# Two-layer graph network over transposed adjacency tiles: a hand-synchronised five-engine program with ring buffers, layer-norm side work and a second pass over the remaining tiles

A Trainium2 kernel in raw Bass, reviewed for correctness before it was run.

## The reference

~~~python
import numpy as np
import jax
import jax.numpy as jnp
def _softmax(x, axis=-1):
    return jax.nn.softmax(x, axis=axis)
def _gelu(x):
    return jax.nn.gelu(x, approximate=True)
def _silu(x):
    return jax.nn.silu(x)
def _sigmoid(x):
    return jax.nn.sigmoid(x)
def _layernorm(x, axis=-1, eps=1e-05):
    m = jnp.mean(x, axis=axis, keepdims=True)
    v = jnp.var(x, axis=axis, keepdims=True)
    return (x - m) / jnp.sqrt(v + eps)
def _scatter_add(tgt, idx, src, axis=0):
    return tgt.at[idx].add(src)
def _segment_sum(src, seg, n):
    return jax.ops.segment_sum(src, seg, n)
kernel_name = 'mk_adj_preln_d2_adj_r2_4e5a16'
def setup_inputs(seed: int=0):
    np.random.seed(seed)
    _w = jnp.asarray
    def _rec_inputs():
        import jax
        import jax.numpy as jnp
        _gk = jax.random.key(seed)
        x = -0.000929 + 1 * jax.random.normal(jax.random.fold_in(_gk, 1), (8192, 128), jnp.float32)
        _w = (1.0 + jnp.arange(8192, dtype=jnp.float32)) ** (-0.5)
        _w = _w / _w.mean()
        _pij = jnp.clip(0.000488281 * _w[:, None] * _w[None, :], 0.0, 1.0)
        _a = jax.random.uniform(jax.random.fold_in(_gk, 2), (8192, 8192)) < _pij
        _a = jnp.logical_or(_a, jnp.eye(8192, dtype=bool))
        _af = _a.astype(jnp.float32)
        _af = _af * jax.random.uniform(jax.random.fold_in(_gk, 3), (8192, 8192), jnp.float32, 0.05, 1)
        adj = _af
        return (x, adj)
    x, adj = _rec_inputs()
    def _L0_gnn_setup():
        import jax, jax.numpy as jnp
        import numpy as np
        CUTOFF = 0.5
        key = jax.random.key(seed)
        k_z, k_d, k_w, k_mu, k_sg = jax.random.split(key, 5)
        N, D_IN, D_OUT = (4096, 128, 128)
        z = jax.random.normal(k_z, (N, D_IN), dtype=jnp.float32)
        dist_matrix = jax.random.uniform(k_d, (N, N), dtype=jnp.float32)
        W = jax.random.normal(k_w, (D_IN, D_OUT), dtype=jnp.float32)
        B = jnp.zeros((D_OUT,), dtype=jnp.float32)
        mu = jax.random.normal(k_mu, (1,), dtype=jnp.float32)
        sigma = jax.random.normal(k_sg, (1,), dtype=jnp.float32)
        return {'z': z, 'dist_matrix': dist_matrix, 'W': W, 'B': B, 'mu': mu, 'sigma': sigma}
    _L0_gnn_all = _L0_gnn_setup()
    _L0_gnn_in = {k: v for k, v in _L0_gnn_all.items() if k in ('W', 'B', 'mu', 'sigma')}
    del _L0_gnn_all
    def _L1_gnn_setup():
        import jax, jax.numpy as jnp
        import numpy as np
        N = 4096
        C_IN = 128
        C_OUT = 128
        key = jax.random.key(seed)
        k1, k2, k3, k4 = jax.random.split(key, 4)
        x = jax.random.normal(k1, (N, C_IN), dtype=jnp.float32)
        adj = jax.random.uniform(k2, (N, N), dtype=jnp.float32)
        mask = jax.random.uniform(k3, (N, N), dtype=jnp.float32)
        W = jax.random.normal(k4, (C_OUT, C_IN), dtype=jnp.float32) * (1.0 / np.sqrt(C_IN))
        return {'x': x, 'adj': adj, 'mask': mask, 'W': W}
    _L1_gnn_all = _L1_gnn_setup()
    _L1_gnn_in = {k: v for k, v in _L1_gnn_all.items() if k in ('W',)}
    del _L1_gnn_all
    return {'x': x, 'adj': adj, 'L0_gnn_W': _L0_gnn_in['W'], 'L0_gnn_B': _L0_gnn_in['B'], 'L0_gnn_mu': _L0_gnn_in['mu'], 'L0_gnn_sigma': _L0_gnn_in['sigma'], 'L1_gnn_W': _L1_gnn_in['W']}
def reference(x, adj, L0_gnn_W, L0_gnn_B, L0_gnn_mu, L0_gnn_sigma, L1_gnn_W):
    import jax
    import jax.numpy as jnp
    def _L0_gnn_ref(z, dist_matrix, W, B, mu, sigma):
        import jax, jax.numpy as jnp
        import numpy as np
        CUTOFF = 0.5
        N = dist_matrix.shape[0]
        h = z @ W + B
        mask = (dist_matrix < CUTOFF) & ~jnp.eye(N, dtype=bool)
        r = jnp.where(mask, dist_matrix, 1.0)
        sens = jnp.exp(-(1.0 / r - 1.0 / mu[0]) ** 2 / (2.0 * sigma[0] ** 2))
        S = jnp.where(mask, sens, 0.0)
        return S @ h
    def _L1_gnn_ref(x, adj, mask, W):
        import jax, jax.numpy as jnp
        import numpy as np
        N = 4096
        C_IN = 128
        C_OUT = 128
        n = adj.shape[0]
        adj_eff = adj * mask + jnp.eye(n, dtype=adj.dtype)
        h = jnp.einsum('nc,oc->no', x, W)
        return jnp.matmul(adj_eff, h)
    h = jnp.maximum(_layernorm(x, axis=-1), 0.0)
    x = x + _L0_gnn_ref(h, adj, L0_gnn_W, L0_gnn_B, L0_gnn_mu, L0_gnn_sigma)
    h = jnp.maximum(_layernorm(x, axis=-1), 0.0)
    x = x + _L1_gnn_ref(h, adj, adj, L1_gnn_W)
    return x
_drawn_inputs = setup_inputs
def setup_inputs(seed=0):
    import zlib
    import numpy as np
    out = dict(_drawn_inputs(seed))
    spreads = {'L0_gnn_B': (0.0, 0.8)}
    factors = {'L0_gnn_W': 7.581}
    for name, (base, spread) in spreads.items():
        noise = np.random.default_rng([zlib.crc32(name.encode()), seed]).standard_normal(out[name].shape)
        drawn = base * np.exp(spread * noise) if base else spread * noise
        out[name] = jnp.asarray(drawn.astype(out[name].dtype))
    for name, factor in factors.items():
        out[name] = (out[name] * factor).astype(out[name].dtype)
    return out
~~~

## The kernel

A first version; none has passed the check yet.

The kernel computes both layers in transposed form. It streams 512×512 adjacency tiles through a four-slot ring, and DVE and ACT turn each tile into sensitivities (mask, Ln, Exp, square, Exp) that PE multiplies with `h1`. While one chunk's first layer runs, the previous chunk is normalised and projected into `h2`. Tiles whose `h2` is already known also feed the second layer through Pool squares, so they are not loaded twice. A second phase squares the remaining tiles on ACT, adds the identity on Pool and finishes against partial sums kept in `acc_dram`. All ordering is by explicit semaphores, with register loops for the repeated chunks.

~~~python
from contextlib import ExitStack
import concourse.bass as bass
from concourse import mybir
ALU = mybir.AluOpType
ACT = mybir.ActivationFunctionType
F32 = mybir.dt.float32
P = 128
D = 128
N = 8192
CHUNK = 512
NC = N // CHUNK
G = CHUNK // P
TILE = G * CHUNK
GROUP = 4
NG = NC // GROUP
A_RING = 4
S_RING = 8
Q_RING = 2
DIAG = CHUNK + P
LN_EPS = 1e-5
CUTOFF = 0.5
TINY = 2.0 ** -60
def order_of(s):
    with_l2, without = iter(range(GROUP * s)), iter(range(GROUP * s, NC))
    n = GROUP * s
    return [next(with_l2) if (i + 1) * n // NC > i * n // NC else next(without) for i in range(NC)]
ORDER = [order_of(s) for s in range(NG)]
L2_BASE = [sum(GROUP * GROUP * r for r in range(s)) for s in range(NG + 1)]
L2_RANK = [[sum(J < GROUP * s for J in ORDER[s][:i]) for i in range(NC + 1)] for s in range(NG)]
PH1 = NC * NC
PH2_N = [NC - GROUP * s for s in range(NG)]
PH2_BASE = [GROUP * sum(PH2_N[:s]) for s in range(NG)]
def l2_before(s, c, i):
    return L2_BASE[s] + (c - GROUP * s) * (GROUP * s) + L2_RANK[s][i]
def l2_before_back(s, c, i, back):
    if i >= back:
        return l2_before(s, c, i - back)
    if isinstance(c, int):
        return l2_before((c - 1) // GROUP, c - 1, i - back + NC) if c else 0
    return l2_before(s, c - 1, i - back + NC)
def ph2_before(s, c, k):
    return PH2_BASE[s] + (c - GROUP * s) * PH2_N[s] + k
def phase1_chunks(eng, body):
    for s in range(NG):
        if s:
            body(s, GROUP * s)
        with eng.Fori(GROUP * s + 1, GROUP * (s + 1)) as c:
            body(s, c)
def phase2_pairs(eng, body, pair0_apart=True, last_apart=False):
    for s in range(NG):
        lo, hi = GROUP * s, GROUP * (s + 1)
        if (s == 0 and pair0_apart) or (s == NG - 1 and last_apart):
            for c in range(lo, hi, 2):
                body(s, c)
        else:
            with eng.Fori(lo // 2, hi // 2) as half:
                body(s, half * 2)
def gnn_program(nc, xT, adjT, W0, B0, mu, sigma, W1T, outT):
    with ExitStack() as ctx:
        def sb(name, shape):
            return ctx.enter_context(nc.sbuf_tensor(name, shape, F32))
        def bank(name):
            return ctx.enter_context(nc.psum_tensor(name, [P, CHUNK], F32))
        def sem(name):
            return ctx.enter_context(nc.semaphore(name))
        acc_dram = nc.dram_tensor("acc_dram", [D, N], F32).ap()
        a_ring = sb("a_ring", [P, A_RING * TILE + CHUNK])
        s_ring = sb("s_ring", [P, S_RING * TILE + CHUNK])
        q_ring = sb("q_ring", [P, Q_RING * TILE])
        h1 = sb("h1", [P, NC * G, D])
        h2 = sb("h2", [P, NC * G, D])
        x_buf = [sb(f"x_buf{n}", [D, CHUNK]) for n in range(2)]
        centred_buf = [sb(f"centred_buf{n}", [D, CHUNK]) for n in range(3)]
        square_buf = [sb(f"square_buf{n}", [D, CHUNK]) for n in range(2)]
        rstd_buf = [sb(f"rstd_buf{n}", [D, CHUNK]) for n in range(2)]
        normed_buf = [sb(f"normed_buf{n}", [D, CHUNK]) for n in range(2)]
        acc_buf = square_buf[1]
        acc_in = rstd_buf
        out_buf = normed_buf
        bias_rows = sb("bias_rows", [P, D])
        w0 = sb("w0", [D, D])
        w1 = sb("w1", [D, D])
        mean_of = sb("mean_of", [D, D])
        eye_strip = sb("eye_strip", [P, (2 * GROUP - 1) * P])
        small = sb("small", [P, 16])
        mu_c, sigma_c, inv_mu, neg_2c, var2, inv_var2, neg_k, c_sq, exp_bias, tiny_c, eps_c = (
            small[:, n:n + 1] for n in range(11))
        p_l1 = bank("p_l1")
        p_l2 = [bank("p_l2a"), bank("p_l2b")]
        p_stat = [bank("p_stat0"), bank("p_stat1")]
        p_proj = [bank("p_proj0"), bank("p_proj1")]
        a_loaded = [sem(f"a_loaded{n}") for n in range(A_RING)]
        x_loaded = [sem("x_loaded0"), sem("x_loaded1")]
        weights_loaded = sem("weights_loaded")
        params_loaded = sem("params_loaded")
        param_step = sem("param_step")
        strip_zeroed = sem("strip_zeroed")
        strip_ready = sem("strip_ready")
        diag_marked = sem("diag_marked")
        premasked = sem("premasked")
        ln_done = sem("ln_done")
        recip_done = sem("recip_done")
        squared = sem("squared")
        sens_done = sem("sens_done")
        s_used = sem("s_used")
        q_ready = sem("q_ready")
        q_used = sem("q_used")
        x1_added = sem("x1_added")
        acc_added = sem("acc_added")
        acc_stored = sem("acc_stored")
        mean_done = sem("mean_done")
        centred = sem("centred")
        dev_squared = sem("dev_squared")
        var_done = sem("var_done")
        log_var_done = sem("log_var_done")
        rstd_done = sem("rstd_done")
        normed = sem("normed")
        projected = sem("projected")
        h_ready = sem("h_ready")
        sq2_ready = sem("sq2_ready")
        eye_added = sem("eye_added")
        final_done = sem("final_done")
        acc_loaded = [sem("acc_loaded0"), sem("acc_loaded1")]
        out_stored = [sem("out_stored0"), sem("out_stored1")]
        def a_tile(slot):
            return a_ring[:, slot * TILE:(slot + 1) * TILE]
        def s_tile(slot):
            return s_ring[:, slot * TILE:(slot + 1) * TILE]
        def q_tile(slot):
            return q_ring[:, slot * TILE:(slot + 1) * TILE]
        def diagonal(ring, slot):
            v = ring[:, slot * TILE:slot * TILE + G * DIAG]
            return v.rearrange("p (g n) -> p g n", g=G)[:, :, 0:P]
        def eye_if_diagonal(J, c, s):
            first = (GROUP - 1 + J - GROUP * s) * P - (c - GROUP * s) * P
            return eye_strip[:, bass.ds(first, P)].unsqueeze(1).to_broadcast([P, G, P])
        def adj_tile(c, J):
            return adjT[bass.ds(c * NC + J, 1), :, :].rearrange("t p n -> p (t n)")
        def columns(dram, c):
            return dram[:, bass.ds(c * CHUNK, CHUNK)]
        block = ctx.enter_context(nc.Block())
        @block.sync
        def _(sp):
            def load_tile(s, c, i):
                J, t = ORDER[s][i], c * NC + i
                if not (isinstance(c, int) and t < A_RING):
                    sp.wait_ge(premasked, t - A_RING + 1)
                    n = l2_before_back(s, c, i, A_RING - 1)
                    if not (isinstance(n, int) and n == 0):
                        sp.wait_ge(q_ready, n)
                sp.dma_start(a_tile(i % A_RING), adj_tile(c, J)).then_inc(a_loaded[i % A_RING], 16)
            def load_x(n):
                if n >= 2:
                    sp.wait_ge(centred, n - 1)
                sp.dma_start(x_buf[n % 2][:, :], columns(xT, n)).then_inc(x_loaded[n % 2], 16)
            load_x(0)
            sp.dma_start(mu_c, mu.partition_broadcast(P)).then_inc(params_loaded, 16)
            sp.dma_start(sigma_c, sigma.partition_broadcast(P)).then_inc(params_loaded, 16)
            load_tile(0, 0, 0)
            sp.dma_start(w0[:, :], W0).then_inc(weights_loaded, 16)
            sp.dma_start(w1[:, :], W1T).then_inc(weights_loaded, 16)
            sp.dma_start(bias_rows[:, :], B0.partition_broadcast(P)).then_inc(weights_loaded, 16)
            load_x(1)
            for i in range(1, NC):
                load_tile(0, 0, i)
                if 2 <= i:
                    load_x(i)
            def chunk(s, c):
                for i in range(NC):
                    load_tile(s, c, i)
                    if i == 3:
                        sp.wait_ge(centred, c + NC - 1)
                        sp.dma_start(x_buf[0][:, :], columns(xT, c - 1)).then_inc(x_loaded[0], 16)
                    if i == 9:
                        sp.wait_ge(acc_added, c)
                        sp.dma_start(columns(acc_dram, c - 1), acc_buf[:, :]).then_inc(acc_stored, 16)
            phase1_chunks(sp, chunk)
            def load_tile2(s, c, k):
                n = ph2_before(s, c, k)
                if isinstance(n, int) and n < A_RING:
                    sp.wait_ge(premasked, PH1 + n - A_RING + 1)
                    sp.wait_ge(q_ready, l2_before(NG - 1, NC - 1, NC + n - A_RING + 1))
                else:
                    sp.wait_ge(sq2_ready, n - A_RING + 1)
                sp.dma_start(a_tile(k % A_RING), adj_tile(c, GROUP * s + k)).then_inc(
                    a_loaded[k % A_RING], 16)
            def pair(s, c0):
                for c in (c0, c0 + 1):
                    for k in range(PH2_N[s]):
                        load_tile2(s, c, k)
                        if c is c0 and isinstance(c0, int) and c0 == 0:
                            if k == 3:
                                sp.wait_ge(centred, 2 * NC - 1)
                                sp.dma_start(x_buf[0][:, :], columns(xT, NC - 1)).then_inc(
                                    x_loaded[0], 16)
                            if k == 9:
                                sp.wait_ge(acc_added, NC)
                                sp.dma_start(columns(acc_dram, NC - 1), acc_buf[:, :]).then_inc(
                                    acc_stored, 16)
            phase2_pairs(sp, pair)
        @block.tensor
        def _(pe):
            def l1(s, c, i):
                J, t = ORDER[s][i], c * NC + i
                if isinstance(c, int) and c == 0:
                    pe.wait_ge(h_ready, J + 1)
                elif i == 0:
                    pe.wait_ge(x1_added, c)
                pe.wait_ge(sens_done, t + 1)
                for g in range(G):
                    last = pe.matmul(p_l1[:, :], h1[:, J * G + g, :],
                                     s_tile(i % S_RING)[:, g * CHUNK:(g + 1) * CHUNK],
                                     start=(i == 0 and g == 0), stop=(i == NC - 1 and g == G - 1))
                last.then_inc(s_used, 1)
            def l2(s, c, i):
                J, r = ORDER[s][i], L2_RANK[s][i]
                if r == 0:
                    pe.wait_ge(acc_added, c)
                pe.wait_ge(h_ready, NC + J + 1)
                pe.wait_ge(q_ready, l2_before(s, c, i) + 1)
                for g in range(G):
                    last = pe.matmul(p_l2[0][:, :], h2[:, J * G + g, :],
                                     q_tile(r % Q_RING)[:, g * CHUNK:(g + 1) * CHUNK],
                                     start=(r == 0 and g == 0),
                                     stop=(r == GROUP * s - 1 and g == G - 1))
                last.then_inc(q_used, 1)
            def mean(n, b):
                if not (isinstance(n, int) and n < 2):
                    pe.wait_ge(rstd_done, n if b is None else n - 1)
                b = b or 0
                pe.matmul(p_stat[b][:, :], mean_of[:, :], x_buf[b][:, :], start=True,
                          stop=True).then_inc(mean_done, 1)
            def variance(n, b):
                pe.wait_ge(dev_squared, n + 1)
                pe.matmul(p_stat[b][:, :], mean_of[:, :], square_buf[b][:, :], start=True,
                          stop=True).then_inc(var_done, 1)
            def project(n, b, w, apart):
                pe.wait_ge(normed, n + 1)
                if not (isinstance(n, int) and n < 2):
                    pe.wait_ge(h_ready, n - 1 if apart else n)
                for g in range(G):
                    last = pe.matmul(p_proj[b][:, g * P:(g + 1) * P],
                                     normed_buf[b][:, g * P:(g + 1) * P], w[:, :],
                                     start=True, stop=True)
                last.then_inc(projected, 1)
            pe.wait_ge(param_step, 2)
            for m in range(NC):
                pe.wait_ge(x_loaded[m % 2], 16 * (m // 2 + 1))
                mean(m, m % 2)
                if m >= 3:
                    l1(0, 0, m - 3)
                variance(m, m % 2)
                if m == 2:
                    pe.wait_ge(weights_loaded, 48)
                if m >= 2:
                    project(m - 2, m % 2, w0, True)
            l1(0, 0, NC - 3)
            project(NC - 2, 0, w0, True)
            l1(0, 0, NC - 2)
            project(NC - 1, 1, w0, True)
            l1(0, 0, NC - 1)
            def chunk(s, c):
                for i in range(NC):
                    l1(s, c, i)
                    if i == 0:
                        mean(c + NC - 1, None)
                    if ORDER[s][i] < GROUP * s:
                        l2(s, c, i)
                    if i == 3:
                        variance(c + NC - 1, 0)
                    if i == 6:
                        project(c + NC - 1, 0, w1, False)
            phase1_chunks(pe, chunk)
            def l2_rest(s, c, par, k):
                J, n = GROUP * s + k, ph2_before(s, c, k)
                if isinstance(c, int) and c == 0:
                    pe.wait_ge(h_ready, NC + J + 1)
                if k < GROUP:
                    pe.wait_ge(eye_added, c * GROUP + k + 1)
                else:
                    pe.wait_ge(sq2_ready, n + 1)
                slot = (par * PH2_N[s] + k) % S_RING
                for g in range(G):
                    last = pe.matmul(p_l2[1 - par][:, :], h2[:, J * G + g, :],
                                     s_tile(slot)[:, g * CHUNK:(g + 1) * CHUNK],
                                     start=(k == 0 and g == 0),
                                     stop=(k == PH2_N[s] - 1 and g == G - 1))
                last.then_inc(s_used, 1)
            def pair(s, c0):
                for par in range(2):
                    c = c0 + par
                    if isinstance(c, int) and c == 1:
                        pe.wait_ge(acc_added, NC)
                    if not (isinstance(c, int) and c < 2):
                        pe.wait_ge(final_done, c - 1)
                    for k in range(PH2_N[s]):
                        l2_rest(s, c, par, k)
                        if isinstance(c, int) and c == 0:
                            if k == 0:
                                pe.wait_ge(x1_added, NC)
                                mean(2 * NC - 1, None)
                            if k == 3:
                                variance(2 * NC - 1, 0)
                            if k == 6:
                                project(2 * NC - 1, 0, w1, False)
            phase2_pairs(pe, pair)
        @block.vector
        def _(dve):
            steps = [0]
            def small_step(instruction):
                steps[0] += 1
                instruction.then_inc(param_step, 1)
                dve.wait_ge(param_step, steps[0])
            dve.memset(eye_strip[:, :], 0.0).then_inc(strip_zeroed, 1)
            small_step(dve.memset(tiny_c, TINY))
            small_step(dve.memset(mean_of[:, :], 1.0 / D))
            small_step(dve.memset(eps_c, LN_EPS))
            dve.wait_ge(params_loaded, 32)
            small_step(dve.reciprocal(inv_mu, mu_c))
            small_step(dve.tensor_scalar(neg_2c, inv_mu, -2.0, None, ALU.mult))
            small_step(dve.tensor_tensor(var2, sigma_c, sigma_c, ALU.mult))
            small_step(dve.tensor_scalar(var2, var2, 2.0, None, ALU.mult))
            small_step(dve.reciprocal(inv_var2, var2))
            small_step(dve.tensor_scalar(neg_k, inv_var2, -1.0, None, ALU.mult))
            small_step(dve.tensor_tensor(c_sq, inv_mu, inv_mu, ALU.mult))
            small_step(dve.tensor_tensor(exp_bias, c_sq, neg_k, ALU.mult))
            dve.wait_ge(strip_ready, 1)
            def premask(s, c, i):
                J, t = ORDER[s][i], c * NC + i
                dve.wait_ge(a_loaded[i % A_RING], 16 * (c * (NC // A_RING) + i // A_RING + 1))
                if GROUP * s <= J < GROUP * (s + 1):
                    d = diagonal(a_ring, i % A_RING)
                    dve.tensor_tensor(d, d, eye_if_diagonal(J, c, s), ALU.add).then_inc(diag_marked, 1)
                    dve.wait_ge(diag_marked, c * GROUP + J - GROUP * s + 1)
                if not (isinstance(c, int) and t < S_RING):
                    dve.wait_ge(s_used, t - S_RING + 1)
                dve.scalar_tensor_tensor(out=s_tile(i % S_RING), in0=a_tile(i % A_RING), scalar=CUTOFF,
                                         in1=a_tile(i % A_RING), op0=ALU.is_lt,
                                         op1=ALU.mult).then_inc(premasked, 1)
            def square(t, slot):
                dve.wait_ge(recip_done, t + 1)
                v = s_tile(slot)
                dve.scalar_tensor_tensor(out=v, in0=v, scalar=neg_2c, in1=v, op0=ALU.add,
                                         op1=ALU.mult).then_inc(squared, 1)
            def centre(n, b, cb):
                dve.wait_ge(mean_done, n + 1)
                dve.tensor_tensor(centred_buf[cb][:, :], x_buf[b][:, :], p_stat[b][:, :],
                                  ALU.subtract).then_inc(centred, 1)
            def norm_relu(n, b, cb, apart):
                dve.wait_ge(rstd_done, n + 1)
                if not (isinstance(n, int) and n < 2):
                    dve.wait_ge(projected, n - 1 if apart else n)
                dve.scalar_tensor_tensor(out=normed_buf[b][:, :], in0=centred_buf[cb][:, :], scalar=0.0,
                                         in1=rstd_buf[b][:, :], op0=ALU.max,
                                         op1=ALU.mult).then_inc(normed, 1)
            def keep_h1(n):
                dve.wait_ge(projected, n + 1)
                if n == 0:
                    dve.wait_ge(weights_loaded, 48)
                dve.tensor_tensor(h1[:, n * G:(n + 1) * G, :],
                                  p_proj[n % 2][:, :].rearrange("p (g n) -> p g n", g=G),
                                  bias_rows[:, :].unsqueeze(1).to_broadcast([P, G, D]),
                                  ALU.add).then_inc(h_ready, 1)
            def keep_h2(c):
                dve.wait_ge(projected, c + NC + 1)
                dve.tensor_copy(h2[:, bass.ds(c * G, G), :],
                                p_proj[0][:, :].rearrange("p (g n) -> p g n", g=G)).then_inc(h_ready, 1)
            def add_x1(c):
                dve.wait_ge(s_used, (c + 1) * NC)
                dve.wait_ge(x_loaded[0], 16 * (c + NC // 2 + 1))
                dve.tensor_tensor(x_buf[0][:, :], p_l1[:, :], x_buf[0][:, :],
                                  ALU.add).then_inc(x1_added, 1)
            def add_acc(s, c, l2_tiles):
                dve.wait_ge(x1_added, c + 1)
                if not (isinstance(c, int) and c == 0):
                    dve.wait_ge(acc_stored, 16 * c)
                if s == 0:
                    dve.tensor_copy(acc_buf[:, :], x_buf[0][:, :]).then_inc(acc_added, 1)
                else:
                    dve.wait_ge(q_used, l2_tiles)
                    dve.tensor_tensor(acc_buf[:, :], p_l2[0][:, :], x_buf[0][:, :],
                                      ALU.add).then_inc(acc_added, 1)
            for i in range(NC):
                premask(0, 0, i)
                centre(i, i % 2, i % 3)
                if i >= 2:
                    square(i - 2, (i - 2) % S_RING)
                    norm_relu(i - 2, i % 2, (i - 2) % 3, True)
                if i >= 3:
                    keep_h1(i - 3)
            norm_relu(NC - 2, 0, (NC - 2) % 3, True)
            keep_h1(NC - 3)
            norm_relu(NC - 1, 1, (NC - 1) % 3, True)
            keep_h1(NC - 2)
            keep_h1(NC - 1)
            def chunk(s, c):
                before = (c - 1) // GROUP if isinstance(c, int) else s
                for i in range(NC):
                    premask(s, c, i)
                    if i == 3:
                        add_x1(c - 1)
                    square(c * NC + i - 2, (i - 2) % S_RING)
                    if i == 4:
                        add_acc(before, c - 1, l2_before(s, c, 0))
                    if i == 5:
                        centre(c + NC - 1, 0, 0)
                    if i == 9:
                        norm_relu(c + NC - 1, 0, 0, False)
                    if i == 11:
                        keep_h2(c - 1)
            phase1_chunks(dve, chunk)
            square(PH1 - 2, (NC - 2) % S_RING)
            square(PH1 - 1, (NC - 1) % S_RING)
            add_x1(NC - 1)
            add_acc(NG - 1, NC - 1, L2_BASE[NG])
            centre(2 * NC - 1, 0, 0)
            norm_relu(2 * NC - 1, 0, 0, False)
            keep_h2(NC - 1)
            def finish(s, c, c0, par):
                dve.wait_ge(s_used, PH1 + ph2_before(s, c, PH2_N[s]))
                dve.wait_ge(acc_loaded[par], 8 * c0 + 16)
                if not (isinstance(c0, int) and c0 == 0):
                    dve.wait_ge(out_stored[par], 8 * c0)
                dve.tensor_tensor(out_buf[par][:, :], p_l2[1 - par][:, :], acc_in[par][:, :],
                                  ALU.add).then_inc(final_done, 1)
            def pair(s, c0):
                for par in range(2):
                    finish(s, c0 + par, c0, par)
            phase2_pairs(dve, pair)
        @block.scalar
        def _(act):
            act.preload_act_table_set("natural_log_exp_and_others")
            act.wait_ge(param_step, 3)
            def log(c, i):
                act.wait_ge(premasked, c * NC + i + 1)
                v = s_tile(i % S_RING)
                act.activation(v, v, ACT.Ln, bias=tiny_c).then_inc(ln_done, 1)
            def reciprocal(t, slot):
                act.wait_ge(ln_done, t + 1)
                v = s_tile(slot)
                act.activation(v, v, ACT.Exp, scale=-1.0).then_inc(recip_done, 1)
            def sensitivity(t, slot):
                act.wait_ge(squared, t + 1)
                v = s_tile(slot)
                act.activation(v, v, ACT.Exp, bias=exp_bias, scale=neg_k).then_inc(sens_done, 1)
            def rstd(n, b, apart):
                act.wait_ge(var_done, n + 1)
                if not (isinstance(n, int) and n < 2):
                    act.wait_ge(normed, n - 1 if apart else n)
                act.activation(rstd_buf[b][:, :], p_stat[b][:, :], ACT.Ln,
                               bias=eps_c).then_inc(log_var_done, 1)
                act.wait_ge(log_var_done, n + 1)
                act.activation(rstd_buf[b][:, :], rstd_buf[b][:, :], ACT.Exp,
                               scale=-0.5).then_inc(rstd_done, 1)
            for i in range(NC):
                log(0, i)
                if i >= 1:
                    reciprocal(i - 1, (i - 1) % S_RING)
                    rstd(i - 1, (i - 1) % 2, True)
                if i == 2:
                    act.wait_ge(param_step, 11)
                if i >= 2:
                    sensitivity(i - 2, (i - 2) % S_RING)
            rstd(NC - 1, 1, True)
            def chunk(s, c):
                for i in range(NC):
                    log(c, i)
                    reciprocal(c * NC + i - 1, (i - 1) % S_RING)
                    sensitivity(c * NC + i - 2, (i - 2) % S_RING)
                    if i == 8:
                        rstd(c + NC - 1, 0, False)
            phase1_chunks(act, chunk)
            reciprocal(PH1 - 1, (NC - 1) % S_RING)
            sensitivity(PH1 - 2, (NC - 2) % S_RING)
            sensitivity(PH1 - 1, (NC - 1) % S_RING)
            def pair(s, c0):
                for par in range(2):
                    c = c0 + par
                    for k in range(PH2_N[s]):
                        n = ph2_before(s, c, k)
                        slot = (par * PH2_N[s] + k) % S_RING
                        act.wait_ge(a_loaded[k % A_RING],
                                    16 * (PH1 // A_RING + 1 + k // A_RING)
                                    + (16 // A_RING) * (PH2_BASE[s] + (c - GROUP * s) * PH2_N[s]))
                        act.wait_ge(s_used, PH1 + n - S_RING + 1)
                        act.activation(s_tile(slot), a_tile(k % A_RING),
                                       ACT.Square).then_inc(sq2_ready, 1)
                        if isinstance(c, int) and c == 0 and k == 7:
                            rstd(2 * NC - 1, 0, False)
            phase2_pairs(act, pair)
        @block.gpsimd
        def _(pool):
            pool.wait_ge(strip_zeroed, 1)
            eye = eye_strip[:, (GROUP - 1) * P:GROUP * P]
            pool.affine_select(out=eye, in_=eye, compare_op=ALU.not_equal, fill=1.0, base=0,
                               pattern=[[-1, P]], channel_multiplier=1).then_inc(strip_ready, 1)
            def square_deviation(n, b, cb, apart):
                pool.wait_ge(centred, n + 1)
                if not (isinstance(n, int) and n < 2):
                    pool.wait_ge(var_done, n - 1 if apart else n)
                pool.tensor_tensor(square_buf[b][:, :], centred_buf[cb][:, :], centred_buf[cb][:, :],
                                   ALU.mult).then_inc(dev_squared, 1)
            for n in range(NC):
                square_deviation(n, n % 2, n % 3, True)
            def square_adj(s, c, i):
                n, r = l2_before(s, c, i), L2_RANK[s][i]
                pool.wait_ge(a_loaded[i % A_RING], 16 * (c * (NC // A_RING) + i // A_RING + 1))
                if not (isinstance(n, int) and n < Q_RING):
                    pool.wait_ge(q_used, n - Q_RING + 1)
                a = a_tile(i % A_RING)
                pool.tensor_tensor(q_tile(r % Q_RING), a, a, ALU.mult).then_inc(q_ready, 1)
            def chunk(s, c):
                for i in range(NC):
                    if i == 6:
                        square_deviation(c + NC - 1, 0, 0, False)
                    if ORDER[s][i] < GROUP * s:
                        square_adj(s, c, i)
            phase1_chunks(pool, chunk)
            square_deviation(2 * NC - 1, 0, 0, False)
            def load_acc(c, par, finished):
                pool.wait_ge(acc_stored, 16 * (c + 1))
                if finished is not None:
                    pool.wait_ge(final_done, finished)
                pool.dma_start(acc_in[par][:, :], columns(acc_dram, c)).then_inc(acc_loaded[par], 16)
            def store_out(c, par):
                pool.wait_ge(final_done, c + 1)
                pool.dma_start(columns(outT, c), out_buf[par][:, :]).then_inc(out_stored[par], 16)
            def add_eye(s, c, par):
                for k in range(GROUP):
                    pool.wait_ge(sq2_ready, ph2_before(s, c, k) + 1)
                    d = diagonal(s_ring, (par * PH2_N[s] + k) % S_RING)
                    pool.tensor_tensor(d, d, eye_if_diagonal(GROUP * s + k, c, s),
                                       ALU.add).then_inc(eye_added, 1)
            def pair(s, c0):
                for par in range(2):
                    c = c0 + par
                    add_eye(s, c, par)
                    if isinstance(c, int) and c == 0:
                        pool.wait_ge(normed, 2 * NC)
                        load_acc(0, 0, None)
                        load_acc(1, 1, None)
                        continue
                    store_out(c - 1, 1 - par)
                    if not (isinstance(c, int) and c == NC - 1):
                        load_acc(c + 1, 1 - par, c)
            phase2_pairs(pool, pair, last_apart=True)
            store_out(NC - 1, 1)
            for par in range(2):
                pool.wait_ge(out_stored[par], 16 * (NC // 2))
def kernel(x, adj, L0_gnn_W, L0_gnn_B, L0_gnn_mu, L0_gnn_sigma, L1_gnn_W):
    import numpy as np
    import concourse.bacc as bacc
    from concourse.bass_utils import run_bass_kernel_spmd
    tiles = np.asarray(adj).reshape(NC, CHUNK, NC, G, P).transpose(0, 2, 4, 3, 1)
    arrays = {
        "xT": np.ascontiguousarray(np.asarray(x).T),
        "adjT": np.ascontiguousarray(tiles).reshape(NC * NC, P, TILE),
        "W0": np.ascontiguousarray(L0_gnn_W),
        "B0": np.ascontiguousarray(L0_gnn_B),
        "mu": np.ascontiguousarray(L0_gnn_mu),
        "sigma": np.ascontiguousarray(L0_gnn_sigma),
        "W1T": np.ascontiguousarray(np.asarray(L1_gnn_W).T),
    }
    nc = bacc.Bacc("TRN2", target_bir_lowering=False, num_devices=1)
    args = [nc.dram_tensor(name, a.shape, mybir.dt.from_np(a.dtype), kind="ExternalInput").ap()
            for name, a in arrays.items()]
    outT = nc.dram_tensor("outT", (D, N), F32, kind="ExternalOutput").ap()
    gnn_program(nc, *args, outT)
    r = run_bass_kernel_spmd(nc, [arrays], core_ids=[0])
    return np.ascontiguousarray(r.results[0]["outT"].T)
~~~

## The check

The check is the build for the chip, then a run in the instruction-level simulator with its race detector on. The run must end, and the outputs must be finite and agree with the reference within bounds. The ways it can end:

A. it passes
B. a data race: two accesses to the same memory (SBUF, PSUM or DRAM) that nothing orders, a PSUM bank conflict among them
C. a semaphore race: a wait that different increments can meet, or an increment or clear that is not ordered with a wait and can change what the wait sees
D. deadlock or hang: instructions wait on each other for ever, whether the build finds the cycle, the simulator stops, or the run times out
E. NaN or inf turns up in an output or on the way
F. wrong values: finite, but they differ from the reference by more than the check allows
G. a read of memory that was never written or still holds another tile's data, or an access out of bounds
H. the build refuses the kernel: no space, an operand or instruction that the hardware rules do not allow, or a check of the builder such as low-precision accumulation
I. the chip stops the program with an error

## The review, before the run

**Order of work at the end of chunk 0 (least trusted).** The prologue skews the pipeline by hand on each engine, so its tail must be traced in program order.

- PE's loop ends with `l1` up to tile 12 and `project` up to 13. The tail is `l1(0, 0, NC - 3)`, `project(NC - 2, 0, w0, True)`, `l1(0, 0, NC - 2)`, `project(NC - 1, 1, w0, True)`, `l1(0, 0, NC - 1)`.
- `l1` of tile 14 executes `pe.wait_ge(sens_done, t + 1)`, that is 15.
- ACT's chunk 0 loop runs `sensitivity(i - 2, ...)`, so it stops at tile 13. `sensitivity(14)` is at i = 0 of chunk 1, behind `log(1, 0)`, which needs `premasked` at 17. It also needs `squared` at 15.
- DVE's chunk 0 loop runs `square(i - 2, ...)`, so it also stops at 13. `premask` of tile 16 and `square(14)` both come in chunk 1, after the prologue's last call, `keep_h1(NC - 1)`.
- `keep_h1(15)` waits for `projected` at 16. The sixteenth increment is PE's `project(NC - 1, ...)`, placed behind `l1` of tile 14.

The cycle is PE `l1(14)` → ACT `sensitivity(14)` → DVE `premask(16)` and `square(14)`, behind `keep_h1(15)` → PE `project(15)`, behind `l1(14)`. Every queue issues in order, so nothing breaks it. `sens_done` stays at 14 and `projected` at 15.

**Start of phase 2.** A second cycle stands there independently.

- PE's `l2_rest(0, 0, 0, 0)` waits for `eye_added` at 1 before `mean(2 * NC - 1, None)`.
- Pool raises `eye_added` only in `add_eye`, behind `square_deviation(2 * NC - 1, 0, 0, False)`, which waits for `centred` at 32.
- DVE's 32nd `centre` needs `mean_done` at 32, which is that same PE `mean`. PE has supplied only 16 + 15 = 31.

**Could something fail earlier, inside chunk 0?**

- Adjacency ring: a load waits `premasked >= t - 3`, so tile t-4 has been read. Pool reads no adjacency tile in chunk 0. Safe.
- `s_ring`: `s_used >= t - 7` frees the slot of tile t-8. Each of the four in-place stages waits on the previous one. Safe.
- `x_buf`: `load_x(n)` waits `centred >= n - 1`; `centre` itself waits for the PE mean. Safe.
- `p_stat`: mean, centre, variance and Ln are chained by `mean_done`, `dev_squared`, `var_done` and `rstd_done`. No bank collision.
- `p_proj` and `normed_buf`: two-deep, guarded by `h_ready >= n - 1` and `projected >= n - 1`. Safe.
- `centred_buf`: three-deep. Pool's read of n-3 precedes `variance(n-3)`, hence `mean(n)` and `centre(n)`. Safe.
- DMA counts: one load in flight per `a_loaded` semaphore; 32 and 48 wait for whole batches. Safe.
- `param_step`: exactly 11 small steps; waits at 2, 3 and 11 cover `mean_of`, `eps_c` and `exp_bias`.
- In-loop progress: `l1(m-3)` needs `keep_h1(m-3)` in DVE step m and `sensitivity(m-3)` in ACT step m-1; neither needs PE's later work. The loop body runs.

**Space.** SBUF comes to 212,544 bytes per partition, against about 208 KiB (212,992) that the Trainium skill's page "SBUF — State Buffer" calls usable. It fits with a few hundred bytes spare, so a build refusal has some chance. PSUM uses seven banks of eight, and 39 semaphores are declared.

**PSUM accumulation.** The `p_l1` and `p_l2` groups have banks to themselves. The four projections in one bank are single matmuls on disjoint columns, which is legal by the rule on the skill's page "PSUM — Partial Sum Buffer".

**Layout and numerics.** The host transpose gives adj[c·512+n, J·512+g·128+p], which matches the matmul operands. The diagonal stride of 640 and the strip offset (3+J-c)·128 are right. Absent edges become 2^60, squared to 2^120, and the last Exp gives 0. The completed square matches the reference.

Chances: A 2%, B 3%, C 1%, D 86%, E 1%, F 1%, G 1%, H 4%, I 1%.

Forecast: D.

## The result

The version deadlocked.

~~~text
DeadlockException: Deadlock detected!
simulate(): machine quiescent with 24 timeline(s) still parked — deadlock:
  core 0 I-1941: parked on DeviceAcquire { device: Engine { engine: PE, component: WAIT_STAGE }, role: OTHER, parts: DeviceParts { mask: 65535, mode: 0 } }
  core 0 I-1941: parked on SemWait { wait: SyncWait { sync_type: semaphore, id: 116, ant_name: Some("sens_done"), wait_mode: sem_ge_imm, wait_value: Some(15), wait_reg: None }, receive_overhead_ns: 29 }
  core 0 I-1942: parked on DeviceAcquire { device: Engine { engine: PE, component: WAIT_STAGE }, role: OTHER, parts: DeviceParts { mask: 65535, mode: 0 } }
  core 0 I-1943: parked on DeviceAcquire { device: Engine { engine: PE, component: WAIT_STAGE }, role: OTHER, parts: DeviceParts { mask: 65535, mode: 0 } }
  core 0 I-1944: parked on DeviceAcquire { device: Engine { engine: PE, component: WAIT_STAGE }, role: OTHER, parts: DeviceParts { mask: 65535, mode: 0 } }
  core 0 I-1946: parked on DeviceAcquire { device: Engine { engine: PE, component: WAIT_STAGE }, role: OTHER, parts: DeviceParts { mask: 65535, mode: 0 } }
  core 0 I-4100: parked on SemWait { wait: SyncWait { sync_type: semaphore, id: 130, ant_name: Some("projected"), wait_mode: sem_ge_imm, wait_value: Some(16), wait_reg: None }, receive_overhead_ns: 7 }
  core 0 I-4102: parked on DeviceAcquire { device: Engine { engine: DVE, component: WAIT_STAGE }, role: OTHER, parts: DeviceParts { mask: 65535, mode: 0 } }
  core 0 I-5635: parked on SemWait { wait: SyncWait { sync_type: semaphore, id: 112, ant_name: Some("premasked"), wait_mode: sem_ge_reg, wait_value: None, wait_reg: Some("Activation_tmp_5632") }, receive_overhead_ns: 8 }
  core 0 I-5637: parked on DeviceAcquire { device: Engine { engine: Activation, component: WAIT_STAGE }, role: OTHER, parts: DeviceParts { mask: 65535, mode: 0 } }
  core 0 I-5639: parked on DeviceAcquire { device: Engine { engine: Activation, component: WAIT_STAGE }, role: OTHER, parts: DeviceParts { mask: 65535, mode: 0 } }
  core 0 I-7123: parked on SemWait { wait: SyncWait { sync_type: semaphore, id: 124, ant_name: Some("centred"), wait_mode: sem_ge_reg, wait_value: None, wait_reg: Some("Pool_tmp_7119") }, receive_overhead_ns: 8 }
  core 0 I-7873: parked on SemWait { wait: SyncWait { sync_type: semaphore, id: 112, ant_name: Some("premasked"), wait_mode: sem_ge_reg, wait_value: None, wait_reg: Some("SP_tmp_133") }, receive_overhead_ns: 0 }
  Core 0: DVE waits for PE, PE waits for ACT, ACT waits for DVE.
  The program has branches, so an instruction said to be still to come may never run.
[cut]
~~~

## The repair

A later version passed the same check. Against the failing version:

~~~diff
--- before.py
+++ after.py
@@ -132,7 +132,7 @@
             v = ring[:, slot * TILE:slot * TILE + G * DIAG]
             return v.rearrange("p (g n) -> p g n", g=G)[:, :, 0:P]
         def eye_if_diagonal(J, c, s):
-            first = (GROUP - 1 + J - GROUP * s) * P - (c - GROUP * s) * P
+            first = c * P + (GROUP - 1 - J) * P
             return eye_strip[:, bass.ds(first, P)].unsqueeze(1).to_broadcast([P, G, P])
         def adj_tile(c, J):
             return adjT[bass.ds(c * NC + J, 1), :, :].rearrange("t p n -> p (t n)")
@@ -144,8 +144,10 @@
             def load_tile(s, c, i):
                 J, t = ORDER[s][i], c * NC + i
                 if not (isinstance(c, int) and t < A_RING):
+                    n = l2_before_back(s, c, i, A_RING - 1)
+                    if not isinstance(n, int):
+                        sp.compute_val(n)
                     sp.wait_ge(premasked, t - A_RING + 1)
-                    n = l2_before_back(s, c, i, A_RING - 1)
                     if not (isinstance(n, int) and n == 0):
                         sp.wait_ge(q_ready, n)
                 sp.dma_start(a_tile(i % A_RING), adj_tile(c, J)).then_inc(a_loaded[i % A_RING], 16)
@@ -175,6 +177,8 @@
                         sp.wait_ge(acc_added, c)
                         sp.dma_start(columns(acc_dram, c - 1), acc_buf[:, :]).then_inc(acc_stored, 16)
             phase1_chunks(sp, chunk)
+            sp.wait_ge(centred, 2 * NC - 1)
+            sp.dma_start(x_buf[0][:, :], columns(xT, NC - 1)).then_inc(x_loaded[0], 16)
             def load_tile2(s, c, k):
                 n = ph2_before(s, c, k)
                 if isinstance(n, int) and n < A_RING:
@@ -188,15 +192,10 @@
                 for c in (c0, c0 + 1):
                     for k in range(PH2_N[s]):
                         load_tile2(s, c, k)
-                        if c is c0 and isinstance(c0, int) and c0 == 0:
-                            if k == 3:
-                                sp.wait_ge(centred, 2 * NC - 1)
-                                sp.dma_start(x_buf[0][:, :], columns(xT, NC - 1)).then_inc(
-                                    x_loaded[0], 16)
-                            if k == 9:
-                                sp.wait_ge(acc_added, NC)
-                                sp.dma_start(columns(acc_dram, NC - 1), acc_buf[:, :]).then_inc(
-                                    acc_stored, 16)
+                        if isinstance(c, int) and c == 0 and k == 9:
+                            sp.wait_ge(acc_added, NC)
+                            sp.dma_start(columns(acc_dram, NC - 1), acc_buf[:, :]).then_inc(
+                                acc_stored, 16)
             phase2_pairs(sp, pair)
         @block.tensor
         def _(pe):
@@ -256,8 +255,8 @@
                     project(m - 2, m % 2, w0, True)
             l1(0, 0, NC - 3)
             project(NC - 2, 0, w0, True)
+            project(NC - 1, 1, w0, True)
             l1(0, 0, NC - 2)
-            project(NC - 1, 1, w0, True)
             l1(0, 0, NC - 1)
             def chunk(s, c):
                 for i in range(NC):
@@ -294,12 +293,12 @@
                     if not (isinstance(c, int) and c < 2):
                         pe.wait_ge(final_done, c - 1)
                     for k in range(PH2_N[s]):
+                        if isinstance(c, int) and c == 0 and k == 0:
+                            pe.wait_ge(x1_added, NC)
+                            mean(2 * NC - 1, None)
                         l2_rest(s, c, par, k)
                         if isinstance(c, int) and c == 0:
-                            if k == 0:
-                                pe.wait_ge(x1_added, NC)
-                                mean(2 * NC - 1, None)
-                            if k == 3:
+                            if k == 1:
                                 variance(2 * NC - 1, 0)
                             if k == 6:
                                 project(2 * NC - 1, 0, w1, False)
@@ -516,7 +515,6 @@
                     if ORDER[s][i] < GROUP * s:
                         square_adj(s, c, i)
             phase1_chunks(pool, chunk)
-            square_deviation(2 * NC - 1, 0, 0, False)
             def load_acc(c, par, finished):
                 pool.wait_ge(acc_stored, 16 * (c + 1))
                 if finished is not None:
@@ -527,6 +525,8 @@
                 pool.dma_start(columns(outT, c), out_buf[par][:, :]).then_inc(out_stored[par], 16)
             def add_eye(s, c, par):
                 for k in range(GROUP):
+                    if isinstance(c, int) and c == 0 and k == 2:
+                        square_deviation(2 * NC - 1, 0, 0, False)
                     pool.wait_ge(sq2_ready, ph2_before(s, c, k) + 1)
                     d = diagonal(s_ring, (par * PH2_N[s] + k) % S_RING)
                     pool.tensor_tensor(d, d, eye_if_diagonal(GROUP * s + k, c, s),
~~~

## Which parts matter

Each of these was run through the same check:

- the repair without its part at lines 135 to 135 (from `first = (GROUP - 1 + J - GROUP * s) * P - (c - GROUP * s) * P`) of the failing version: passed the check
- the repair without its part at lines 147 to 148 (from `sp.wait_ge(premasked, t - A_RING + 1)`) of the failing version: passed the check
- the repair without its part at lines 178 to 199 (from `def load_tile2(s, c, k):`) of the failing version: passed the check
- the repair without its part at lines 297 to 302 (from `l2_rest(s, c, par, k)`) of the failing version: passed the check
- the repair without its part at lines 519 to 530 (from `square_deviation(2 * NC - 1, 0, 0, False)`) of the failing version: passed the check
- only the part of the repair at lines 135 to 135 (from `first = (GROUP - 1 + J - GROUP * s) * P - (c - GROUP * s) * P`) of the failing version: deadlocked, as before

## Why

**The fault** is the order of PE's last three calls in the prologue:

`l1(0, 0, NC - 2)`
`project(NC - 1, 1, w0, True)`
`l1(0, 0, NC - 1)`

The waiter and the holder on each engine, in code order:

- PE: `l1(0, 0, NC - 2)` comes first. It waits `pe.wait_ge(sens_done, t + 1)` with t = 14, so 15. `project(NC - 1, 1, w0, True)`, which gives the sixteenth `projected`, stands behind it.
- ACT: the prologue runs `sensitivity(i - 2, ...)`, so it ends at tile 13 and leaves `sens_done` at 14. Chunk 1 begins with `log(c, 0)`, which waits for `premasked` at 17. `sensitivity` of tile 14 stands behind that.
- DVE: `keep_h1(NC - 1)` is the prologue's last call and waits for `projected` at 16. `premask` of tile 16 and `square` of tile 14 stand behind it in chunk 1.

So PE waits for ACT, ACT for DVE and DVE for PE. The tool prints the same ring.

The parked waits agree. `sens_done` at immediate 15 is `l1` of tile 14. `projected` at immediate 16 on DVE is `keep_h1(15)`. ACT's register wait on `premasked` is chunk 1's first `log`. SP and Pool are victims. By count, SP waits for `premasked` at 17 before loading chunk 1's fifth tile (`premasked` is 16), and Pool waits for `centred` at 17 in `square_deviation`.

**The cure** is the swap that puts `project(NC - 1, 1, w0, True)` ahead of `l1(0, 0, NC - 2)`. This projection needs `normed` at 16 and `h_ready` at 14. DVE supplies both in its tail before `keep_h1(NC - 1)`, using no more than 14 `projected` increments. `keep_h1(15)` then passes. `premask` of tile 16 needs `s_used` at 9, and PE has given 14. ACT goes on to `sensitivity` of tile 14. The cycle is removed, not hidden from the check.

The swap was run neither alone nor taken out alone. The message, the count above and its presence in every run that passed point to it.

**Start of phase 2.** By hand count the failing version holds a second cycle. PE's first `l2_rest` waits for `eye_added` at 1, and `mean(2 * NC - 1, None)` stands behind it. On Pool, `square_deviation(2 * NC - 1, 0, 0, False)` comes first and waits for `centred` at 32; `add_eye` stands behind it. DVE's 32nd `centre` needs the 32nd `mean_done`, which is that PE `mean`.

The repair breaks this in two places. PE issues `mean` before the first `l2_rest`, and Pool moves `square_deviation` to k == 2 of `add_eye`. The repair without either one passed, so one is enough. The repair without both, and the swap without both, are not run, so no run shows this second stop; the printed one comes first.

**Other parts.**

- `first = c * P + (GROUP - 1 - J) * P` mirrors the strip offset. Both forms select the identity only when J equals c and zeros otherwise. Alone it deadlocked as before; without it the repair passed.
- The early `sp.compute_val(n)` and SP's earlier `x_buf` load each proved unneeded when left out singly.

## On a chip

The chip would hang as well: three engines wait on semaphores that only instructions behind each other's waits can raise, and PE's matmuls start in program order. The Trainium skill's page "Debugging Trainium Hangs" lists an unsatisfiable set of semaphore waits as a cause of kernel-level hangs; no run on a chip is shown.

## The review in hindsight

The review was right in letter and in cause. The deciding step was to write out the tail in program order on each engine and to see that ACT and DVE stop at tile 13: "it stops at tile 13. `sensitivity(14)` is at i = 0 of chunk 1, behind `log(1, 0)`". With that it predicted `sens_done` at 14 and `projected` at 15. The tool's parked waits for 15 and 16 match.

The second cycle, at the start of phase 2, follows from the code by count. No run reaches it in the failing version, and the part runs show only that either of two changes suffices to avoid it. "A second cycle stands there independently" is therefore a sound count that remains untested.

## What to carry to other kernels

Where a software pipeline is skewed by hand, write out the last trips of the prologue on every engine, in program order, up to the first trip of the next loop. For each wait there, find the instruction that supplies the last increment and list what stands in front of it in its own queue. Work that another engine needs before it can leave the prologue must not stand behind a wait for work from the next loop that itself needs that engine to have left it. Where two repairs each break one cycle, leaving out one at a time shows neither to be needed, so leave out both before calling them unrelated.
